# Wavelet token mixing, state-space scan and quantised gated feed-forward

A Trainium2 kernel in raw Bass, and a series of changes to it. Each change is traced through the code, then its result is given.

The kernel runs a wavelet token mixer, a state-space mixer and an 8-bit quantised gated feed-forward layer, with one hand-written instruction stream per engine and semaphores as the only order between engines. Its printed loops fix `R` at 8 and `TILES` at 6, so `NBLK` is 4, `NPAIR` is 8, `NT` is 5 and `NU` is 22. Gated products fill the 22 units of `act`, made by the vector engine or, for `POOL_UNITS`, by the pool engine; their maxima give one scale, and the scalar and vector engines round the units in `QUANT_ORDER` before the vector engine clamps them into `act_q`. The tensor engine then forms the down product of eight row pairs in eight PSUM banks, with the last tile reusing `bank[0]`. The vector engine scales each pair into one of four slots of `scaled`, the pool engine (for `POOL_PAIRS`) or the vector engine adds `h` into `res`, and the sync engine stores it.

## The inputs

The reference program's inputs, by name, type and shape:

~~~text
x: float32 [8, 256, 256, 1]
L0_tok_Wa: float32 [1024, 1]
L0_tok_ba: float32 [1]
L0_tok_Wd1: float32 [3072, 3]
L0_tok_bd1: float32 [3]
L0_tok_Wd2: float32 [12288, 3]
L0_tok_bd2: float32 [3]
L0_tok_Wd3: float32 [49152, 3]
L0_tok_bd3: float32 [3]
L0_attn_A: float32 [64]
L0_attn_Wb: float32 [256, 64]
L0_attn_bb: float32 [64]
L0_attn_Wc: float32 [64, 256]
L0_attn_bc: float32 [256]
L0_attn_Wd: float32 [256, 256]
L0_attn_bd: float32 [256]
L0_attn_Wdelta: float32 [256, 64]
L0_attn_bdelta: float32 [64]
L0_ffn_clip_x: float32 [1]
L0_ffn_clip_down: float32 [1]
L0_ffn_w_gate: float32 [704, 256]
L0_ffn_w_up: float32 [704, 256]
L0_ffn_w_down: float32 [256, 704]
~~~

## The kernel

This version passes the check below. Parts that the changes do not touch are left out, as marked.

~~~python
from contextlib import ExitStack
import concourse.bass as bass
from concourse import mybir
def build_tower(nc, x, dot_weights, mixer_weights, channel_params, row_params, gate_rows, up_rows, down_rows, out):
    fp32, bf16, i16 = mybir.dt.float32, mybir.dt.bfloat16, mybir.dt.int16
    ALU, ACT, AX = mybir.AluOpType, mybir.ActivationFunctionType, mybir.AxisListType
    ABSMAX = bass.bass_isa.ReduceOp.absmax
    P = 128
    IMAGES, T, C, _ = x.shape
    HALVES = 2
    B = IMAGES // HALVES
    S = P // B
    R = T // S
    CH = C // P
    HID = P // 2
    INTER = down_rows.shape[2] - HID
    NT = INTER // P
    REST = INTER - NT * P
    TILES = NT + 1
    BLK = 512
    NBLK = HALVES * P * R // BLK
    TPB = BLK // P
    PAIR = B // 2 * T
    QMAX = 127.0
    EPS = 1e-5
    NW = 10
    A_, V_, H_, D_ = range(4)
    REF_ORDER = (H_, V_, D_)
    with ExitStack() as ctx:
        def sb(name, shape, dt=fp32):
            return ctx.enter_context(nc.sbuf_tensor(name, shape, dt))
        def sem(name):
            return ctx.enter_context(nc.semaphore(name))
        class Arena:
            def __init__(self, name, floats):
                self.tensor, self.floats, self.at = sb(name, [P, floats]), floats, 0
# ... lines 37 to 49 left out
            def clear(self):
                self.at = 0
# ... lines 52 to 136 left out
        diag = sb("diag", [P, CH, P])
        dn_row = sb("dn_row", [P, C])
        out_row = sb("out_row", [P, C])
        sig = sb("sig", [P, 3, 2])
        xmax = sb("xmax", [P, 3])
# ... lines 142 to 148 left out
        xq = state_mem.take([P, HALVES, R, C], bf16, 2)
        xqT = state_mem.take([P, NBLK, CH, BLK], bf16, 2)
        NU = NBLK * NT + NBLK // 2
        SIL, UPS = 5, 2
        silu = state_mem.take([P, SIL, BLK])
        early.clear()
        act = early.take([P, NU, BLK])
        amax = sb("amax", [P, NU // 2])
        amaxg = sb("amaxg", [P, NU // 2])
        amax1 = sb("amax1", [P, 1])
        ascale = sb("ascale", [P, 1])
        ainv = sb("ainv", [P, 1])
        raw.clear()
        act_i = raw.take([P, NU, BLK], i16, 2)
        up_s = raw.take([P, UPS, BLK])
        middle.clear()
        act_q = middle.take([P, NU, BLK], bf16, 2)
        WARM = (14, 20, 31, 6)
        NPAIR = HALVES * R // 2
        state_mem.clear()
        scaled = state_mem.take([P, 4, 2 * C])
        early.clear()
        res = early.take([P, NPAIR, 2 * C])
        bank = [ctx.enter_context(nc.psum_tensor(f"bank{n}", [P, 512], fp32)) for n in range(8)]
        OWN = [4, 0]
        def own(half, k):
            return bank[OWN[half] + k]
        def xq_bank(k, c):
            n = 6 + c if k == 0 else 6 + (k + 1) % 2
            at = 0 if k == 0 else c * BLK
            return bank[n][:, :].bitcast(bf16)[:, at:at + BLK]
        def down_bank(n, i):
            return bank[0 if (n, i) == (NPAIR - 1, 1) else n]
        x_in = [sem(f"x_in{n}") for n in range(3)]
        wT_in = sem("wT_in")
# ... lines 184 to 196 left out
        delta_ready, rate_ready, bbar_ready = sem("delta_ready"), sem("rate_ready"), sem("bbar_ready")
        alog_ready, edn_ready, eup_ready, hT_ready = sem("alog_ready"), sem("edn_ready"), sem("eup_ready"), sem("hT_ready")
        mix_done, mix_added, bias3_ready = sem("mix_done"), sem("mix_added"), sem("bias3_ready")
        acol_a, acol_b, acol_ready = sem("acol_a"), sem("acol_b"), sem("acol_ready")
        winv_ready, wi_ready, wq_ready = sem("winv_ready"), sem("wi_ready"), sem("wq_ready")
        wqT_psum, wqT_ready = sem("wqT_psum"), sem("wqT_ready")
        diag_ready, dn_psum = sem("diag_ready"), sem("dn_psum")
        clip_e = sem("clip_e")
        xmax_ready, gmax_ready, xinv_ready = sem("xmax_ready"), sem("gmax_ready"), sem("xinv_ready")
        xqi_ready, gscale_ready = sem("xqi_ready"), sem("gscale_ready")
        xq_ready, xqT_psum, xqT_ready = sem("xq_ready"), sem("xqT_psum"), sem("xqT_ready")
        gate_done, up_done, silu_ready, act_ready = sem("gate_done"), sem("up_done"), sem("silu_ready"), sem("act_ready")
        amax_ready, amaxg_ready, ainv_ready = sem("amax_ready"), sem("amaxg_ready"), sem("ainv_ready")
        xqT_dve_ready, up_out, pool_act_ready = sem("xqT_dve_ready"), sem("up_out"), sem("pool_act_ready")
        acti_ready, actq_ready = sem("acti_ready"), sem("actq_ready")
        down_done, scaled_ready, res_ready = sem("down_done"), sem("scaled_ready"), sem("res_ready")
        dve_res_ready, stored = sem("dve_res_ready"), sem("stored")
        class Steps:
            def __init__(self, engine, semaphore):
                self.engine, self.semaphore, self.n = engine, semaphore, 0
            def mark(self, instruction):
                self.n += 1
                instruction.then_inc(self.semaphore, 1)
                return self.n
            def wait(self, n):
                self.engine.wait_ge(self.semaphore, n)
            def link(self, instruction):
                self.wait(self.mark(instruction))
        units = []
        for k in range(NBLK):
            units += [(t, k, None) for t in range(NT)]
            if k % 2:
                units.append((NT, k - 1, k))
        unit_of = {}
        for u, (t, k0, k1) in enumerate(units):
            unit_of[t, k0] = u
            if k1 is not None:
                unit_of[t, k1] = u
        UNITS_BY_BLOCK = [sum(1 for _, k0, k1 in units if max(k0, k1 or 0) <= k) for k in range(NBLK)]
        QUANT_ORDER, BLOCK_DONE = [], {}
        for k in range(NBLK):
            if k % 2 == 0:
                QUANT_ORDER.append(unit_of[NT, k])
            QUANT_ORDER += [unit_of[t, k] for t in range(NT)]
            BLOCK_DONE[k] = len(QUANT_ORDER)
        ROUND_ON_DVE = QUANT_ORDER[0:6:2] + QUANT_ORDER[6::3]
        POOL_PAIRS = (0, 1, 2, 3, 4)
        POOL_UNITS = (1, 3, 5, 7, 9, 11, 13, 15, 17, 19)
        def pool_units(n):
            return sum(1 for u in range(n) if u in POOL_UNITS)
        def dve_units(n):
            return n - pool_units(n)
        block = ctx.enter_context(nc.Block())
        @block.sync
        def _(sp_eng):
            xv = x.rearrange("(h b) (s r) c o -> h (b s) r (c o)", h=HALVES, s=S)
            sp_eng.dma_start(xt[:, 0, 0:R // 2, :], xv[0][:, 0:R // 2, :]).then_inc(x_in[0], 16)
            sp_eng.dma_start(xt[:, 0, R // 2:R, :], xv[0][:, R // 2:R, :]).then_inc(x_in[1], 16)
            sp_eng.dma_start(wT[:, :], dot_weights).then_inc(wT_in, 16)
            sp_eng.dma_start(xt[:, 1, :, :], xv[1]).then_inc(x_in[2], 16)
            sp_eng.dma_start(rows_in[:, :], row_params).then_inc(rows_sem, 16)
            sp_eng.dma_start(cols[:, :], channel_params).then_inc(col_in, 16)
            sp_eng.dma_start(wg_f[:, :, :], gate_rows).then_inc(gate_in, 16)
            sp_eng.dma_start(wu_f[:, :, :], up_rows).then_inc(up_in, 16)
            sp_eng.dma_start(wdn_f[:, :, :], down_rows).then_inc(down_in, 16)
            sp_eng.dma_start(mixer_w[:, :], mixer_weights).then_inc(mixer_in, 16)
            ov = out.rearrange("(h b) (s q r) c -> h q (b s) (r c)", h=HALVES, s=S, r=2)
            on_dve = 0
            for n in range(NPAIR):
                for cut in ((slice(0, 2 * C),) if n < NPAIR - 1 else (slice(0, C), slice(C, 2 * C))):
                    if n in POOL_PAIRS:
                        sp_eng.wait_ge(res_ready, POOL_PAIRS.index(n) + 1)
                    else:
                        on_dve += 1
                        sp_eng.wait_ge(dve_res_ready, on_dve)
                    sp_eng.dma_start(ov[n // (R // 2)][n % (R // 2)][:, cut], res[:, n, cut]).then_inc(stored, 16)
            sp_eng.wait_ge(stored, 16 * (NPAIR + 1))
        @block.gpsimd
        def _(pool):
            seq = Steps(pool, pool_seq)
            seq.mark(nc.gpsimd.memset(ident[:, :], 0.0))
            seq.link(nc.gpsimd.memset(ones[:, :], 1.0))
            nc.gpsimd.affine_select(out=ident[:, :], in_=ident[:, :], compare_op=ALU.not_equal, fill=1.0, base=0,
                                    pattern=[[-1, P]], channel_multiplier=1).then_inc(ident_ready, 1)
            seq.link(nc.gpsimd.affine_select(out=same_image[:, :], in_=ones[:, :], compare_op=ALU.is_ge, fill=0.0,
                                             base=0, pattern=[[-S, B], [0, S]], channel_multiplier=1))
            nc.gpsimd.affine_select(out=same_image[:, :], in_=same_image[:, :], compare_op=ALU.is_ge, fill=0.0,
                                    base=S - 1, pattern=[[S, B], [0, S]], channel_multiplier=-1).then_inc(pool_seq, 1)
            seq.n += 1
            seq.link(nc.gpsimd.memset(strip_mask[:, :, :], 0.0))
            for level, (lo, hi) in enumerate(((0, 3), (3, 6), (6, NW))):
                for b in range(B):
                    step = seq.mark(nc.gpsimd.affine_select(
                        out=strip_mask[:, lo:hi, :], in_=strip_mask[:, lo:hi, :], compare_op=ALU.not_equal,
                        fill=0.5 ** (level + 1), base=-S * b, pattern=[[0, hi - lo], [-1, S]], channel_multiplier=1))
                    seq.wait(step)
            seq.mark(nc.gpsimd.memset(minus_half[:, :], -0.5))
            for k, scale in enumerate((0.25, 0.0625, 0.015625, 0.015625)):
                seq.mark(nc.gpsimd.memset(level_scale[:, k:k + 1], scale))
            seq.mark(nc.gpsimd.memset(ones3[:, :], 1.0))
            seq.link(nc.gpsimd.memset(restart[:, :], 1.0))
            seq.link(nc.gpsimd.memset(restart[:, 0:PAIR:T], 0.0))
# ... lines 299 to 312 left out
            for k in range(3):
                seq.link(nc.gpsimd.tensor_scalar(bsel[:, k, :], bpart[:, k, :], row_of3[:, k:k + 1], None, ALU.mult))
            seq.link(nc.gpsimd.tensor_tensor(bsel[:, 0, :], bsel[:, 0, :], bsel[:, 1, :], ALU.add))
            nc.gpsimd.tensor_tensor(bias3[:, :], bsel[:, 0, :], bsel[:, 2, :], ALU.add).then_inc(bias3_ready, 1)
            def inverse_std(n):
                norm, half = divmod(n, HALVES)
                pool.wait_ge(var_ready, n + 1)
                nc.gpsimd.tensor_tensor(rstd[:, norm, half, :], var[:, norm, half, :], minus_half[:, :],
                                        ALU.pow).then_inc(rstd_ready, 1)
# ... lines 322 to 324 left out
            nc.gpsimd.partition_all_reduce(gmax[:, :], xmax[:, :], P, ABSMAX).then_inc(gmax_ready, 1)
            for m, u in enumerate(POOL_UNITS):
                pool.wait_ge(silu_ready, u + 1)
                pool.wait_ge(up_out, m + 1)
                nc.gpsimd.tensor_tensor(act[:, u, :], up_s[:, m % UPS, :], silu[:, u % SIL, :],
                                        ALU.mult).then_inc(pool_act_ready, 1)
            pool.wait_ge(amax_ready, NU // 2)
            nc.gpsimd.partition_all_reduce(amaxg[:, :], amax[:, :], P, ABSMAX).then_inc(amaxg_ready, 1)
            for n in POOL_PAIRS:
                half, g = divmod(n, R // 2)
                pool.wait_ge(scaled_ready, POOL_PAIRS.index(n) + 1)
                nc.gpsimd.tensor_tensor(res[:, n, :], scaled[:, n % 4, :],
                                        h[:, half, 2 * g:2 * g + 2, :].rearrange("p r c -> p (r c)"),
                                        ALU.add).then_inc(res_ready, 1)
        @block.tensor
        def _(pe):
            def transpose(dst, src, eye):
                return nc.tensor.transpose(dst, src, eye)
            def keep_warm(count, into):
                for _ in range(count):
                    nc.tensor.matmul(into[:, :], ident16[:, :], restart[:, 0:PAIR // 2].bitcast(bf16), start=True, stop=True)
            def bands_transposed(half):
                pieces = [band[0][:, half, b, r * P:(r + 1) * P] for b in REF_ORDER for r in range(4)]
                pieces += [band[1][:, half, b, :] for b in REF_ORDER]
                pieces += [band[2][:, half, :, :].rearrange("p b n -> p (b n)")]
                for n, piece in enumerate(pieces):
                    if n == 0:
                        pe.wait_ge(bands[half], 1)
# ... lines 353 to 359 left out
            def dots(half):
                lg = own(half, 0)
                pe.wait_ge(wT_in, 16)
                for b in range(3):
                    pe.wait_ge(bT_ready[half], b + 1)
                    for r in range(4):
                        nc.tensor.matmul(lg[:, 0:3 * S], bandT[:, half, 4 * b + r, :],
                                         wT1[:, b, :, r::4], start=(b + r == 0), stop=(b == 2 and r == 3))
                pe.wait_ge(bT_ready[half], 4)
                for b in range(3):
# ... lines 370 to 373 left out
            def logits(half):
                if half == 0:
                    pe.wait_ge(rows_sem, 16)
                    pe.wait_ge(consts, 1)
                pe.wait_ge(part_ready, half + 1)
                lz = own(half, 0)[:, NW * S:NW * S + NW]
                nc.tensor.matmul(lz, same_image[:, :], part[:, half, :], start=True, stop=False)
                nc.tensor.matmul(lz, ones[0:1, :], bias10, start=False, stop=True).then_inc(logits_done, 1)
            def ffn_weights_transposed():
                for n in range(36):
# ... lines 384 to 390 left out
                    if kind < 2:
                        src = (wg_q, wu_q)[kind][:, t, c * P:(c + 1) * P]
                    else:
                        src = wdn_q[:, c, t * P:(t + 1) * P]
                    dst = own(0, n // 8 % 4)[:, :].bitcast(bf16)[:, (n % 8) * P:(n % 8 + 1) * P]
# ... lines 396 to 404 left out
            def xn_transposed(half, g):
                for c in range(CH):
                    for i in range(4):
                        r = 4 * g + i
                        if half == 1 and r >= R - 2:
                            pe.wait_ge(xn_late_ready, r - R + 3)
                        else:
                            pe.wait_ge(xn_ready, half * R + r + 1)
                        last = transpose(own(half, 2 * g + c)[:, i * P:(i + 1) * P],
                                         xn[:, half, r, c * P:(c + 1) * P], ident[:, :])
                    last.then_inc(xnT_psum, 1)
            def projections(half):
                if half == 0:
                    pe.wait_ge(mixer_in, 16)
                pe.wait_ge(xnT_ready, 4 * half + 4)
                for k, w in enumerate((wdel_t, wb_t)):
                    for pair in range(2):
                        for c in range(CH):
                            last = nc.tensor.matmul(own(half, k)[pair * HID:(pair + 1) * HID, :], w[:, c, :],
                                                    xnT[:, half, c, pair * PAIR:(pair + 1) * PAIR],
                                                    start=(c == 0), stop=(c == CH - 1))
                    last.then_inc(proj_done, 1)
            MIX = [2, 3, 0, 1]
# ... lines 428 to 493 left out
            def down_tile(n, i, t, start, stop):
                k = 2 * n // TPB
                q = (2 * n + i) % TPB
                rows = slice(0, P) if t < NT else slice((k % 2) * REST, (k % 2 + 1) * REST)
                return nc.tensor.matmul(down_bank(n, i)[:, i * C:(i + 1) * C],
                                        act_q[rows, unit_of[t, k], q * P:(q + 1) * P], wdT[rows, t, :],
                                        start=start, stop=stop, skip_group_check=True)
            def down_first_block():
                for m, t in enumerate((NT, *range(NT))):
                    pe.wait_ge(actq_ready, m + 1)
                    for n in range(TPB // 2):
                        for i in range(2):
                            last = down_tile(n, i, t, start=(m == 0 and i == 0), stop=(m == NT))
                        if m == NT:
                            last.then_inc(down_done, 1)
            def down(n):
                pe.wait_ge(actq_ready, BLOCK_DONE[2 * n // TPB])
                for i in range(2):
                    if (n, i) == (NPAIR - 1, 1):
                        pe.wait_ge(scaled_ready, 1)
                    for t in range(TILES):
                        last = down_tile(n, i, t, start=(t == 0), stop=(t == NT))
                    if i == 1 or n == NPAIR - 1:
                        last.then_inc(down_done, 1)
            pe.wait_ge(ident_ready, 1)
            pe.wait_ge(x_in[0], 16)
# ... lines 520 to 557 left out
        def _(sc):
            seq = Steps(sc, act_seq)
            def coefficients():
                sc.wait_ge(col_in, 16)
                seq.mark(nc.scalar.activation(acol[:, 3:4], cols[:, 0:1], ACT.Relu))
                seq.link(nc.scalar.activation(acol[:, 0:1], cols[:, 0:1], ACT.Abs))
                seq.link(nc.scalar.activation(acol[:, 1:2], acol[:, 0:1], ACT.Exp, scale=-1.0))
                nc.scalar.activation(sig[:, 0, :], cols[:, 3:5], ACT.Exp, scale=-1.0).then_inc(clip_e, 1)
                nc.scalar.activation(acol[:, 2:3], acol[:, 1:2], ACT.Ln, bias=1.0).then_inc(acol_a, 1)
            def bands_out(half, groups):
                for g in groups:
                    sc.wait_ge(bT_psum[half], g + 1)
                    nc.scalar.activation(bandT[:, half, 4 * g:4 * g + 4, :].rearrange("p n q -> p (n q)"),
                                         own(half, g)[:, :], ACT.Copy).then_inc(bT_ready[half], 1)
            def softmax_exp(half):
                sc.wait_ge(z_ready, half + 1)
                nc.scalar.activation(ez[:, half, :], zc[:, half, :], ACT.Exp).then_inc(ez_ready, 1)
            def scale_vertical(half):
                sc.wait_ge(wts_ready, half + 1)
                for n in (2, 1, 0):
                    nc.scalar.activation(vband[n][:, half, :], band[n][:, half, V_, :], ACT.Copy,
                                         scale=wts[:, half, 3 * n + 1:3 * n + 2]).then_inc(v_ready, 1)
# ... lines 580 to 590 left out
            def ffn_weights_out(groups):
                for g in groups:
                    n = min(8, 36 - 8 * g)
                    sc.wait_ge(wqT_psum, g + 1)
                    nc.scalar.activation(wqT[:, 8 * g:8 * g + n, :].rearrange("p n q -> p (n q)"),
                                         own(0, g % 4)[:, :].bitcast(bf16)[:, 0:n * P], ACT.Copy).then_inc(wqT_ready, 1)
                if 4 in groups:
                    sc.wait_ge(dn_psum, 1)
                    nc.scalar.activation(dn_row[:, :], own(0, 1)[:, 0:C], ACT.Copy).then_inc(wqT_ready, 1)
            def normalise(norm, half, rows):
                sc.wait_ge(nmr_ready, norm * HALVES + half + 1)
                for r in rows:
                    nc.scalar.activation(xn[:, half, r, :], h[:, half, r, :], ACT.Identity,
                                         bias=nmr[:, norm, half, r:r + 1],
                                         scale=rstd[:, norm, half, r:r + 1]).then_inc(xn_ready, 1)
            def xn_out(half):
                for g in range(2):
                    for c in range(CH):
                        k = 2 * g + c
                        sc.wait_ge(xnT_psum, 4 * half + k + 1)
                        dst = xnT[:, half, c, :].rearrange("p (q r) -> p r q", r=R)[:, 4 * g:4 * g + 4, :]
                        nc.scalar.activation(dst, own(half, k)[:, :].rearrange("p (r q) -> p r q", r=4),
                                             ACT.Copy).then_inc(xnT_ready, 1)
            def softplus(half):
                sc.wait_ge(proj_done, 2 * half + 1)
                step = seq.mark(nc.scalar.activation(za[:, half, :], own(half, 0)[:, :], ACT.Abs, bias=cols[:, 2:3]))
                nc.scalar.activation(relu[:, half, :], own(half, 0)[:, :], ACT.Relu, bias=cols[:, 2:3]).then_inc(relu_ready, 1)
                seq.wait(step)
                seq.link(nc.scalar.activation(za[:, half, :], za[:, half, :], ACT.Exp, scale=-1.0))
                nc.scalar.activation(sp[:, half, :], za[:, half, :], ACT.Ln, bias=1.0).then_inc(sp_ready, 1)
            def decay_rate(half):
                sc.wait_ge(delta_ready, half + 1)
                if half == 0:
                    sc.wait_ge(acol_ready, 1)
                nc.scalar.activation(rate[:, :], delta[:, :], ACT.Copy, scale=acol[:, 4:5]).then_inc(rate_ready, 1)
            def decays(half):
                sc.wait_ge(alog_ready, half + 1)
                v = lambda t: t[:, half, :].rearrange("p (a t) -> p a t", t=T)
                nc.scalar.activation(v(edn)[:, :, 1:T], v(alog)[:, :, 0:T - 1], ACT.Exp, scale=-1.0).then_inc(edn_ready, 1)
                nc.scalar.activation(eup[:, half, :], alog[:, half, :], ACT.Exp).then_inc(eup_ready, 1)
# ... lines 631 to 658 left out
            def xq_out(k):
                sc.wait_ge(xqT_psum, k + 2)
                nc.scalar.activation(xqT[:, k, :, :].rearrange("p c t -> p (c t)"),
                                     bank[6 + (k + 1) % 2][:, :].bitcast(bf16), ACT.Copy).then_inc(xqT_ready, 1)
            sc.wait_ge(xinv_ready, 1)
            nc.scalar.activation(xq_i[:, 0, TPB:R, :], xn[:, 0, TPB:R, :], ACT.Copy, scale=xinv[:, :]).then_inc(xqi_ready, 1)
            sc.wait_ge(xqT_psum, 1)
            nc.scalar.activation(xqT[:, 0, 0, :], xq_bank(0, 0), ACT.Copy).then_inc(xqT_ready, 1)
# ... lines 667 to 686 left out
            for u in QUANT_ORDER:
                if u not in ROUND_ON_DVE:
                    nc.scalar.activation(act_i[:, u, :], act[:, u, :], ACT.Copy, scale=ainv[:, :]).then_inc(acti_ready, 1)
        @block.vector
        def _(dve):
            seq = Steps(dve, dve_seq)
            tt, ts, stt = nc.vector.tensor_tensor, nc.vector.tensor_scalar, nc.vector.scalar_tensor_tensor
            def analyse_level(n, half):
                rows, width = R >> n, C >> (n + 1)
                lh = lohi[n]
                if n == 0:
                    src = xt[:, half, :, :]
                    for q in range(2 if half == 0 else 1):
                        dve.wait_ge(x_in[q if half == 0 else 2], 16)
                        rr = slice(q * R // 2, (q + 1) * R // 2) if half == 0 else slice(0, R)
                        tt(lh[:, 0, rr, :], src[:, rr, 0::2], src[:, rr, 1::2], ALU.add)
                        step = seq.mark(tt(lh[:, 1, rr, :], src[:, rr, 0::2], src[:, rr, 1::2], ALU.subtract))
                else:
                    src = band[n - 1][:, half, A_, :].rearrange("p (r c) -> p r c", r=rows)
                    tt(lh[:, 0, :, :], src[:, :, 0::2], src[:, :, 1::2], ALU.add)
                    step = seq.mark(tt(lh[:, 1, :, :], src[:, :, 0::2], src[:, :, 1::2], ALU.subtract))
                seq.wait(step)
                dst = band[n][:, half, :, :].rearrange("p b (r c) -> p b r c", c=width)
                for op, lo in ((ALU.subtract, H_), (ALU.add, A_)):
# ... lines 711 to 714 left out
            def own_strips(half):
                if half == 0:
                    dve.wait_ge(consts, 1)
                    nc.vector.tensor_copy(ident16[:, :], ident[:, :])
                dve.wait_ge(dots_done, half + 1)
                seq.link(tt(picked[:, half, :, :].rearrange("p j s -> p (j s)"), own(half, 0)[:, 0:NW * S],
                            strip_mask[:, :, :].rearrange("p j s -> p (j s)"), ALU.mult))
                nc.vector.tensor_reduce(part[:, half, :], picked[:, half, :, :], AX.X, ALU.add).then_inc(part_ready, 1)
            def shifted_logits(half):
                dve.wait_ge(logits_done, half + 1)
                lz = own(half, 0)[:, NW * S:NW * S + NW]
                l9 = lz[:, 0:9].rearrange("p (l j) -> p l j", j=3)
                seq.mark(ts(zc[:, half, 9:10], lz[:, 9:10], -1.0, None, ALU.mult))
                seq.link(nc.vector.tensor_reduce(top[:, half, :], l9, AX.X, ALU.max))
                tt(zc[:, half, 0:9].rearrange("p (l j) -> p l j", j=3), l9,
                   top[:, half, :].unsqueeze(2).to_broadcast([P, 3, 3]), ALU.subtract).then_inc(z_ready, 1)
            def band_weights(half):
# ... lines 732 to 737 left out
                tt(wts[:, half, :].rearrange("p (l j) -> p l j", j=3), e9,
                   rscl[:, half, 0:3].unsqueeze(2).to_broadcast([P, 3, 3]), ALU.mult).then_inc(wts_ready, 1)
                dve.wait_ge(wts_ready, half + 1)
                seq.mark(ts(avg3[:, half, :], band[2][:, half, A_, :], rscl[:, half, 3:4], None, ALU.mult))
                seq.link(ts(wneg[:, half, :], wts[:, half, :], -1.0, None, ALU.mult))
            def synthesise_level(n, half):
# ... lines 744 to 751 left out
                for odd, w in enumerate((wts, wneg)):
                    step = seq.mark(stt(dst[:, 1, odd::2, :], bandv[:, D_, :, :], w[:, half, 3 * n + 2:3 * n + 3], vert,
                                        ALU.mult, ALU.add))
                seq.wait(step)
                full = rec[n] if n else h[:, half, :, :]
                tt(full[:, :, 0::2], dst[:, 0, :, :], dst[:, 1, :, :], ALU.add)
                seq.link(tt(full[:, :, 1::2], dst[:, 0, :, :], dst[:, 1, :, :], ALU.subtract))
            def moments(norm, half, n):
                return seq.mark(nc.vector.bn_stats(stats[:, norm, half, 2 * n:2 * n + 2, :].rearrange("p r k -> p (r k)"),
                                                   h[:, half, 2 * n:2 * n + 2, :].rearrange("p r c -> p c r")))
            def variances(norm, half, step):
                seq.wait(step)
                ts(var[:, norm, half, :], stats[:, norm, half, :, 2], 1.0 / C, EPS, ALU.mult, ALU.add).then_inc(var_ready, 1)
            def centre(norm, half):
                dve.wait_ge(rstd_ready, norm * HALVES + half + 1)
                stt(nmr[:, norm, half, :], stats[:, norm, half, :, 1], -1.0, rstd[:, norm, half, :],
                    ALU.mult, ALU.mult).then_inc(nmr_ready, 1)
            def normalise_rows(norm, rows):
                dve.wait_ge(nmr_ready, norm * HALVES + 2)
                for r in rows:
                    ts(xn[:, 1, r, :], h[:, 1, r, :], rstd[:, norm, 1, r:r + 1], nmr[:, norm, 1, r:r + 1], ALU.mult,
                       ALU.add).then_inc(xn_late_ready, 1)
            def small_coefficients():
                dve.wait_ge(acol_a, 1)
                seq.link(tt(acol[:, 4:5], acol[:, 2:3], acol[:, 3:4], ALU.add))
                ts(acol[:, 4:5], acol[:, 4:5], -1.0, None, ALU.mult).then_inc(acol_ready, 1)
                dve.wait_ge(clip_e, 1)
                seq.link(ts(sig[:, 1, :], sig[:, 0, :], 1.0, None, ALU.add))
                seq.link(nc.vector.reciprocal(sig[:, 2, :], sig[:, 1, :]))
                seq.link(ts(sig[:, 2, :], sig[:, 2, :], 1.0 / QMAX, None, ALU.mult))
            def weight_maxima(kind):
                if kind < 2:
                    dve.wait_ge((gate_in, up_in)[kind], 16)
                    src = (wg_f, wu_f)[kind][:, :, :]
                    dst = wabs[:, kind, :]
                else:
                    dve.wait_ge(down_in, 16)
                    src, dst = wdn_f[:, :, 0:INTER], wabs[:, 2, 0:CH]
                return seq.mark(nc.vector.tensor_reduce(dst, src, AX.X, ALU.max, apply_absolute_value=True))
            def weight_scales(step):
                seq.wait(step)
                for kind, n in ((0, TILES), (1, TILES), (2, CH)):
                    step = seq.mark(ts(wscale[:, kind, 0:n], wabs[:, kind, 0:n], 1.0 / QMAX, None, ALU.mult))
                seq.wait(step)
                for kind, n in ((0, TILES), (1, TILES), (2, CH)):
                    last = nc.vector.reciprocal(winv[:, kind, 0:n], wscale[:, kind, 0:n])
                last.then_inc(winv_ready, 1)
                for c in range(CH):
                    last = ts(diag[:, c, :], ident[:, :], wscale[:, 2, c:c + 1], None, ALU.mult)
                last.then_inc(diag_ready, 1)
            def clamp_weights(kind):
                dve.wait_ge(wi_ready, kind + 1)
                src, dst = ((wg_i, wg_q), (wu_i, wu_q), (wdn_i, wdn_q))[kind]
                ts(dst[:, :, :], src[:, :, :], QMAX, -QMAX - 1.0, ALU.min, ALU.max).then_inc(wq_ready, 1)
            def state_inputs(half):
                dve.wait_ge(sp_ready, half + 1)
# ... lines 808 to 811 left out
                stt(bbar[:, half, :], own(half, 1)[:, :], cols[:, 1:2], delta[:, :],
                    ALU.add, ALU.mult).then_inc(bbar_ready, 1)
                dve.wait_ge(rate_ready, half + 1)
                seq.link(nc.vector.tensor_tensor_scan(csum[:, :], restart[:, :], rate[:, :], 0.0,
                                                      ALU.mult, ALU.add))
                ts(alog[:, half, :], csum[:, :], -20.0, 20.0, ALU.max, ALU.min).then_inc(alog_ready, 1)
            def state(half):
                dve.wait_ge(edn_ready, half + 1)
                dve.wait_ge(bbar_ready, half + 1)
                seq.link(tt(bsh[:, :], bbar[:, half, :], edn[:, half, :], ALU.mult))
                seq.link(nc.vector.tensor_tensor_scan(hs[:, :], restart[:, :], bsh[:, :], 0.0,
                                                      ALU.mult, ALU.add))
                dve.wait_ge(eup_ready, half + 1)
                tt(hT[:, half, :], eup[:, half, :], hs[:, :], ALU.mult).then_inc(hT_ready, 1)
            def add_mix(half, pairs):
                for n in pairs:
                    dve.wait_ge(mix_done, half * R // 2 + n + 1)
                    rows = h[:, half, 2 * n:2 * n + 2, :].rearrange("p r c -> p (r c)")
                    tt(rows, own(half, (2, 3, 0, 1)[n])[:, :], rows, ALU.add).then_inc(mix_added, 1)
                    dve.wait_ge(mix_added, half * R // 2 + n + 1)
                    step = moments(1, half, n)
                return step
            def maximum(half, k, rows):
                return nc.vector.tensor_reduce(xmax[:, k:k + 1], xn[:, half, rows, :].rearrange("p r c -> p (r c)"), AX.X,
                                               ALU.max, apply_absolute_value=True)
# ... lines 837 to 880 left out
            dve.wait_ge(xn_ready, (HALVES + 1) * R - 2)
            maximum(0, 0, slice(0, R)).then_inc(xmax_ready, 1)
            centre(1, 1)
            normalise_rows(1, range(R // 2, R))
            dve.wait_ge(xn_late_ready, 2 + R // 2)
            maximum(1, 1, slice(R // 2, R)).then_inc(xmax_ready, 1)
            dve.wait_ge(xn_ready, (HALVES + 1) * R - 2 + R // 2)
            maximum(1, 2, slice(0, R // 2)).then_inc(xmax_ready, 1)
            dve.wait_ge(gmax_ready, 1)
            seq.link(tt(gmax1[:, :], gmax[:, 0:1], gmax[:, 1:2], ALU.max))
            seq.link(stt(xscale[:, :], gmax1[:, :], gmax[:, 2:3], sig[:, 2, 0:1], ALU.max, ALU.mult))
            nc.vector.reciprocal(xinv[:, :], xscale[:, :]).then_inc(xinv_ready, 1)
            dve.wait_ge(xinv_ready, 1)
            def quantise_input(k):
                half, g = divmod(k, R // TPB)
                rows = slice(g * TPB, (g + 1) * TPB)
                if k == 1:
                    dve.wait_ge(xqi_ready, 1)
                else:
                    seq.link(ts(xq_i[:, half, rows, :], xn[:, half, rows, :], xinv[:, 0:1], None, ALU.mult))
                ts(xq[:, half, rows, :], xq_i[:, half, rows, :], QMAX, -QMAX - 1.0, ALU.min, ALU.max).then_inc(xq_ready, 1)
            quantise_input(0)
            ts(gscale[:, :, :], wscale[:, 0:2, :], xscale[:, 0:1], None, ALU.mult).then_inc(gscale_ready, 1)
            quantise_input(1)
            dve.wait_ge(xqT_psum, 2)
            nc.vector.tensor_copy(xqT[:, 0, 1, :], xq_bank(0, 1)).then_inc(xqT_dve_ready, 1)
            dve.wait_ge(gscale_ready, 1)
            quantise_input(2)
            def pair_maximum(m):
                dve.wait_ge(act_ready, dve_units(2 * m + 2))
                if pool_units(2 * m + 2):
                    dve.wait_ge(pool_act_ready, pool_units(2 * m + 2))
                nc.vector.tensor_reduce(amax[:, m:m + 1], act[:, 2 * m:2 * m + 2, :].rearrange("p a t -> p (a t)"),
                                        AX.X, ALU.max, apply_absolute_value=True).then_inc(amax_ready, 1)
            for u, (t, k0, k1) in enumerate(units):
                if u not in POOL_UNITS:
                    dve.wait_ge(silu_ready, u + 1)
                    dve.wait_ge(up_done, u + 1)
                    stt(act[:, u, :], bank[2 * (u % 3) + 1][:, :], gscale[:, 1, t:t + 1], silu[:, u % SIL, :],
                        ALU.mult, ALU.mult).then_inc(act_ready, 1)
                if u == 0:
                    quantise_input(3)
                    dve.wait_ge(xqT_psum, 3)
                    nc.vector.tensor_copy(xqT[:, 1, :, :].rearrange("p c t -> p (c t)"),
                                          bank[6][:, :].bitcast(bf16)).then_inc(xqT_dve_ready, 1)
                if u % 2 and u >= 3:
                    pair_maximum(u // 2 - 1)
            pair_maximum(NU // 2 - 1)
            dve.wait_ge(amaxg_ready, 1)
            seq.link(nc.vector.tensor_reduce(amax1[:, :], amaxg[:, :], AX.X, ALU.max))
            seq.link(tt(ascale[:, :], amax1[:, :], sig[:, 2, 1:2], ALU.mult))
            nc.vector.reciprocal(ainv[:, :], ascale[:, :]).then_inc(ainv_ready, 1)
            dve.wait_ge(ainv_ready, 1)
            def clamp(u):
                ts(act_q[:, u, :], act_i[:, u, :], QMAX, -QMAX - 1.0, ALU.min, ALU.max).then_inc(actq_ready, 1)
            def residual(n, first, tiles):
                half, g = divmod(n, R // 2)
                cut = slice(first * C, (first + tiles) * C)
                rows = h[:, half, 2 * g:2 * g + 2, :].rearrange("p r c -> p (r c)")[:, cut]
                step = tt(scaled[:, n % 4, cut].rearrange("p (i c) -> p i c", i=tiles),
                          down_bank(n, first)[:, cut].rearrange("p (i c) -> p i c", i=tiles),
                          out_row[:, :].unsqueeze(1).to_broadcast([P, tiles, C]), ALU.mult)
                if n in POOL_PAIRS:
                    step.then_inc(scaled_ready, 1)
                else:
                    seq.link(step)
                    step = tt(res[:, n, cut], scaled[:, n % 4, cut], rows, ALU.add)
                    step.then_inc(dve_res_ready, 1)
            def slot_free(n):
                if n >= 4 and n - 4 in POOL_PAIRS:
                    dve.wait_ge(res_ready, POOL_PAIRS.index(n - 4) + 1)
            def scaled_pair(n):
                dve.wait_ge(down_done, n + 1)
                slot_free(n)
                residual(n, 0, 2)
            rounded, on_act = {}, 0
            for m, u in enumerate(QUANT_ORDER + [None]):
                if u in ROUND_ON_DVE:
                    rounded[u] = seq.mark(ts(act_i[:, u, :], act[:, u, :], ainv[:, 0:1], None, ALU.mult))
                if m:
                    v = QUANT_ORDER[m - 1]
                    if v in rounded:
                        seq.wait(rounded[v])
                    else:
                        on_act += 1
                        dve.wait_ge(acti_ready, on_act)
                    clamp(v)
                    if m == BLOCK_DONE[0]:
                        seq.link(ts(out_row[:, :], dn_row[:, :], ascale[:, 0:1], None, ALU.mult))
                    for n in range(TPB // 2):
                        if m == BLOCK_DONE[NBLK - 2] + 2 * n:
                            scaled_pair(n)
            for n in range(TPB // 2, NPAIR - 1):
                scaled_pair(n)
            dve.wait_ge(down_done, NPAIR)
            slot_free(NPAIR - 1)
            residual(NPAIR - 1, 0, 1)
            dve.wait_ge(down_done, NPAIR + 1)
            residual(NPAIR - 1, 1, 1)
def laid_out(i):
    import numpy as np
    P, C, HID = 128, 256, 64
    w3, w2, w1 = (np.asarray(i[f"L0_tok_Wd{k}"]) for k in (3, 2, 1))
    level1 = w3.reshape(3, P, P, 3).transpose(2, 0, 3, 1).reshape(P, -1)
    level2 = w2.reshape(3, 32, P, 3).transpose(2, 0, 3, 1).reshape(P, -1)
    level3 = np.zeros((4, 32, 4, 32), np.float32)
    level3[0, :, 3, :] = np.asarray(i["L0_tok_Wa"]).reshape(32, 32).T
    for k, band in enumerate((2, 1, 3)):
        level3[band, :, 0:3, :] = w1.reshape(3, 32, 32, 3)[k].transpose(1, 2, 0)
    dot_weights = np.concatenate([level1, level2, level3.reshape(P, -1)], 1)
    def by_channel(w):
        return np.asarray(w).reshape(2, P, -1).transpose(1, 0, 2).reshape(P, -1)
    mixer_weights = np.concatenate([by_channel(i["L0_attn_Wdelta"]), by_channel(i["L0_attn_Wb"]),
                                    by_channel(i["L0_attn_Wd"]), np.tile(np.asarray(i["L0_attn_Wc"]), (2, 1))], 1)
    per_channel = [np.tile(np.asarray(i[n]), P // len(i[n]))
                   for n in ("L0_attn_A", "L0_attn_bb", "L0_attn_bdelta", "L0_ffn_clip_x", "L0_ffn_clip_down")]
    rows = [np.asarray(i[n]) for n in ("L0_attn_bc", "L0_attn_bd", "L0_tok_bd3", "L0_tok_bd2", "L0_tok_bd1", "L0_tok_ba")]
    def by_tile(w):
        w = np.asarray(w)
        return np.concatenate([w, w[-HID:]]).reshape(-1, P, C).transpose(1, 0, 2)
    down = np.asarray(i["L0_ffn_w_down"])
    down = np.concatenate([down, down[:, -HID:]], 1).reshape(2, P, -1).transpose(1, 0, 2)
    return {"x": np.asarray(i["x"]), "dot_weights": dot_weights, "mixer_weights": mixer_weights,
            "channel_params": np.stack(per_channel, 1), "row_params": np.tile(np.concatenate(rows), (3, 1)),
            "gate_rows": by_tile(i["L0_ffn_w_gate"]), "up_rows": by_tile(i["L0_ffn_w_up"]), "down_rows": down}
def kernel(**inputs):
    import numpy as np
    import concourse.bacc as bacc
    from concourse.bass_utils import run_bass_kernel_spmd
    nc = bacc.Bacc("TRN2", target_bir_lowering=False, num_devices=1)
    arrays, args = {}, []
    for name, a in laid_out(inputs).items():
        a = np.ascontiguousarray(a)
        arrays[f"in_{name}"] = a
        args.append(nc.dram_tensor(f"in_{name}", a.shape, mybir.dt.from_np(a.dtype), kind="ExternalInput").ap())
    shape = inputs["x"].shape[:3]
    args.append(nc.dram_tensor("out", shape, mybir.dt.float32, kind="ExternalOutput").ap())
    build_tower(nc, *args)
    return run_bass_kernel_spmd(nc, [arrays], core_ids=[0]).results[0]["out"]
~~~

## The check

Each version is built for the chip and then run in the instruction-level simulator with its race detector on. The run must end, and the outputs must be finite and agree with the reference within bounds. A version can fail by a data race (a PSUM bank conflict among them), a semaphore race, a deadlock, NaN or inf, wrong values, a read of memory that it has not written, or a refusal by the build. The simulator fills memory that was never written with NaN and refuses most reads of bytes that still belong to an earlier tile.

## Change 1, to the kernel above

~~~diff
--- before.py
+++ after.py
@@ -239,7 +239,7 @@
                 QUANT_ORDER.append(unit_of[NT, k])
             QUANT_ORDER += [unit_of[t, k] for t in range(NT)]
             BLOCK_DONE[k] = len(QUANT_ORDER)
-        ROUND_ON_DVE = QUANT_ORDER[0:6:2] + QUANT_ORDER[6::3]
+        ROUND_ON_DVE = QUANT_ORDER[0:6:2] + QUANT_ORDER[7::5]
         POOL_PAIRS = (0, 1, 2, 3, 4)
         POOL_UNITS = (1, 3, 5, 7, 9, 11, 13, 15, 17, 19)
         def pool_units(n):
@@ -923,9 +923,10 @@
                     dve.wait_ge(xqT_psum, 3)
                     nc.vector.tensor_copy(xqT[:, 1, :, :].rearrange("p c t -> p (c t)"),
                                           bank[6][:, :].bitcast(bf16)).then_inc(xqT_dve_ready, 1)
-                if u % 2 and u >= 3:
-                    pair_maximum(u // 2 - 1)
-            pair_maximum(NU // 2 - 1)
+                if u % 2 == 0 and u >= 4:
+                    pair_maximum(u // 2 - 2)
+            for m in (NU // 2 - 2, NU // 2 - 1):
+                pair_maximum(m)
             dve.wait_ge(amaxg_ready, 1)
             seq.link(nc.vector.tensor_reduce(amax1[:, :], amaxg[:, :], AX.X, ALU.max))
             seq.link(tt(ascale[:, :], amax1[:, :], sig[:, 2, 1:2], ALU.mult))
@@ -946,12 +947,10 @@
                     seq.link(step)
                     step = tt(res[:, n, cut], scaled[:, n % 4, cut], rows, ALU.add)
                     step.then_inc(dve_res_ready, 1)
-            def slot_free(n):
+            def scaled_pair(n):
+                dve.wait_ge(down_done, n + 1)
                 if n >= 4 and n - 4 in POOL_PAIRS:
                     dve.wait_ge(res_ready, POOL_PAIRS.index(n - 4) + 1)
-            def scaled_pair(n):
-                dve.wait_ge(down_done, n + 1)
-                slot_free(n)
                 residual(n, 0, 2)
             rounded, on_act = {}, 0
             for m, u in enumerate(QUANT_ORDER + [None]):
@@ -973,7 +972,6 @@
             for n in range(TPB // 2, NPAIR - 1):
                 scaled_pair(n)
             dve.wait_ge(down_done, NPAIR)
-            slot_free(NPAIR - 1)
             residual(NPAIR - 1, 0, 1)
             dve.wait_ge(down_done, NPAIR + 1)
             residual(NPAIR - 1, 1, 1)
~~~

The change gives `ROUND_ON_DVE` a sparser tail, runs `pair_maximum` later for columns 0 to 8, and folds `slot_free` into `scaled_pair`, dropping its separate call for the last pair. Two things are to be checked: whether every column of `amax` is still written once after its two units of `act`, and whether the pool engine has finished reading pair `NPAIR - 5` from `scaled` before `residual(NPAIR - 1, 0, 1)` writes that slot.

The loop over `units` runs `u` from 0 to 21, and `if u % 2 == 0 and u >= 4:` holds at 4, 6, up to 20, giving `m` from 0 to 8. The loop after it adds 9 and 10. Column `m` waits for `dve_units(2 * m + 2)` and `pool_units(2 * m + 2)`, which together count every unit below `2 * m + 2`. All 11 columns are written once, after their units.

`scaled` is indexed `n % 4`, so pair 7 writes slot 3, which the pool engine reads for pair 3 before raising `res_ready` to 4. The guard now exists only in `scaled_pair`, called for `n` up to 6, and its largest count is `POOL_PAIRS.index(2) + 1`, which is 3. Between `scaled_pair(6)` and `residual(NPAIR - 1, 0, 1)` stands only `dve.wait_ge(down_done, NPAIR)`, raised by `down`, which does not wait on `res_ready`.

The Trainium skill (Trainium Architecture — The Big Picture) says engines synchronise only through semaphores. The vector engine can overwrite slot 3 while pair 3 is still being read there, which is a data race.

Verdict: it fails with a data race.

Result: the version failed with a data race.

~~~text
RaceCondition: Single-core race (core 0)
WRITE(state_mem) without proper synchronization with prior op READ(state_mem) which is Pool instruction #71, but this WRITE is only synchronized with Pool instructions through #70.
Prior Instruction I-234 :  PL TensorTensor wait:S[scaled_ready]>=4 out=[dt.float32@early_set+1536:[[14208, 128], [1, 512]]] in=[dt.float32@state_mem_set+1536:[[11264, 128], [1, 512]], dt.float32@h0_set+1536:[[4096, 128], [1, 512]]] op=AluOpType.add  update:S[res_ready]++1
Current Instruction I-1659 : DVE TensorTensor wait:S[down_done]>=8 out=[dt.float32@state_mem_set+1536:[[11264, 128], [1, 256]]] in=[dt.float32@bank7_set:[[512, 128], [1, 256]], dt.float32@out_row_set:[[256, 128], [1, 256]]] op=AluOpType.mult  update:S[dve_seq]++1
~~~

## Change 2, to the kernel above

~~~diff
--- before.py
+++ after.py
@@ -923,9 +923,10 @@
                     dve.wait_ge(xqT_psum, 3)
                     nc.vector.tensor_copy(xqT[:, 1, :, :].rearrange("p c t -> p (c t)"),
                                           bank[6][:, :].bitcast(bf16)).then_inc(xqT_dve_ready, 1)
-                if u % 2 and u >= 3:
-                    pair_maximum(u // 2 - 1)
-            pair_maximum(NU // 2 - 1)
+                if u % 2 == 0 and u >= 4:
+                    pair_maximum(u // 2 - 2)
+            for m in (NU // 2 - 2, NU // 2 - 1):
+                pair_maximum(m)
             dve.wait_ge(amaxg_ready, 1)
             seq.link(nc.vector.tensor_reduce(amax1[:, :], amaxg[:, :], AX.X, ALU.max))
             seq.link(tt(ascale[:, :], amax1[:, :], sig[:, 2, 1:2], ALU.mult))
@@ -933,6 +934,19 @@
             dve.wait_ge(ainv_ready, 1)
             def clamp(u):
                 ts(act_q[:, u, :], act_i[:, u, :], QMAX, -QMAX - 1.0, ALU.min, ALU.max).then_inc(actq_ready, 1)
+            rounded, on_act, clamped = {}, 0, 0
+            for m, u in enumerate(QUANT_ORDER + [None]):
+                if u in ROUND_ON_DVE:
+                    rounded[u] = seq.mark(ts(act_i[:, u, :], act[:, u, :], ainv[:, 0:1], None, ALU.mult))
+                if m:
+                    v = QUANT_ORDER[m - 1]
+                    if v in rounded:
+                        seq.wait(rounded[v])
+                    else:
+                        on_act += 1
+                        dve.wait_ge(acti_ready, on_act)
+                    clamp(v)
+            seq.link(ts(out_row[:, :], dn_row[:, :], ascale[:, 0:1], None, ALU.mult))
             def residual(n, first, tiles):
                 half, g = divmod(n, R // 2)
                 cut = slice(first * C, (first + tiles) * C)
@@ -946,34 +960,12 @@
                     seq.link(step)
                     step = tt(res[:, n, cut], scaled[:, n % 4, cut], rows, ALU.add)
                     step.then_inc(dve_res_ready, 1)
-            def slot_free(n):
+            for n in range(NPAIR):
+                dve.wait_ge(down_done, n + 1)
                 if n >= 4 and n - 4 in POOL_PAIRS:
                     dve.wait_ge(res_ready, POOL_PAIRS.index(n - 4) + 1)
-            def scaled_pair(n):
-                dve.wait_ge(down_done, n + 1)
-                slot_free(n)
-                residual(n, 0, 2)
-            rounded, on_act = {}, 0
-            for m, u in enumerate(QUANT_ORDER + [None]):
-                if u in ROUND_ON_DVE:
-                    rounded[u] = seq.mark(ts(act_i[:, u, :], act[:, u, :], ainv[:, 0:1], None, ALU.mult))
-                if m:
-                    v = QUANT_ORDER[m - 1]
-                    if v in rounded:
-                        seq.wait(rounded[v])
-                    else:
-                        on_act += 1
-                        dve.wait_ge(acti_ready, on_act)
-                    clamp(v)
-                    if m == BLOCK_DONE[0]:
-                        seq.link(ts(out_row[:, :], dn_row[:, :], ascale[:, 0:1], None, ALU.mult))
-                    for n in range(TPB // 2):
-                        if m == BLOCK_DONE[NBLK - 2] + 2 * n:
-                            scaled_pair(n)
-            for n in range(TPB // 2, NPAIR - 1):
-                scaled_pair(n)
-            dve.wait_ge(down_done, NPAIR)
-            slot_free(NPAIR - 1)
+                if n < NPAIR - 1:
+                    residual(n, 0, 2)
             residual(NPAIR - 1, 0, 1)
             dve.wait_ge(down_done, NPAIR + 1)
             residual(NPAIR - 1, 1, 1)
~~~

The change delays `pair_maximum`, finishes all rounding and clamping before any residual work, and replaces `scaled_pair` and `slot_free` with one loop over the pairs. Two things are to be checked: whether the last pair still waits on `down_done` and `res_ready` before its slot of `scaled` is written, and whether the tensor engine's waits on `actq_ready` and `scaled_ready` can all be met in the new order.

The loop `for n in range(NPAIR):` runs to `n = 7`. There it waits for `down_done` 8 and, since pair 3 is in `POOL_PAIRS`, for `res_ready` 4, and `if n < NPAIR - 1:` skips the body. `residual(NPAIR - 1, 0, 1)` follows and writes slot 3 of `scaled`. `res_ready` 4 means the pool engine has finished pair 3 in that slot, and `down_done` 8 means tile 0 of pair 7 is complete in `bank[7]`. Both are covered.

The 22 clamps wait on `acti_ready` and the vector engine's own `dve_seq`, neither raised by the tensor engine, so `actq_ready` reaches 22, the value of `BLOCK_DONE[3]`. The tensor engine raises `down_done` to 8 before its only wait on `scaled_ready`: 2 in the first block, 5 for pairs 2 to 6, 1 for tile 0 of pair 7. `residual(0, 0, 2)` needs `down_done` 1 and raises `scaled_ready`, so tile 1 follows and makes 9.

`pair_maximum` covers columns 0 to 8 in the loop and 9 and 10 after it, the 11 the pool engine awaits.

Verdict: it passes the check.

Result: the version passed the check.

## Change 3, to the kernel above

This one passes the check and is taken as given; a later change starts from it.

~~~diff
--- before.py
+++ after.py
@@ -239,9 +239,9 @@
                 QUANT_ORDER.append(unit_of[NT, k])
             QUANT_ORDER += [unit_of[t, k] for t in range(NT)]
             BLOCK_DONE[k] = len(QUANT_ORDER)
-        ROUND_ON_DVE = QUANT_ORDER[0:6:2] + QUANT_ORDER[6::3]
+        ROUND_ON_DVE = QUANT_ORDER[0:6:2] + QUANT_ORDER[7::5]
         POOL_PAIRS = (0, 1, 2, 3, 4)
-        POOL_UNITS = (1, 3, 5, 7, 9, 11, 13, 15, 17, 19)
+        POOL_UNITS = (3, 6, 8, 10, 12, 14, 16, 18)
         def pool_units(n):
             return sum(1 for u in range(n) if u in POOL_UNITS)
         def dve_units(n):
~~~

## Change 4, to the kernel above

~~~diff
--- before.py
+++ after.py
@@ -239,8 +239,8 @@
                 QUANT_ORDER.append(unit_of[NT, k])
             QUANT_ORDER += [unit_of[t, k] for t in range(NT)]
             BLOCK_DONE[k] = len(QUANT_ORDER)
-        ROUND_ON_DVE = QUANT_ORDER[0:6:2] + QUANT_ORDER[6::3]
-        POOL_PAIRS = (0, 1, 2, 3, 4)
+        ROUND_ON_DVE = QUANT_ORDER[0:6:2] + QUANT_ORDER[7::5]
+        POOL_PAIRS = (0, 1, 2, 3)
         POOL_UNITS = (1, 3, 5, 7, 9, 11, 13, 15, 17, 19)
         def pool_units(n):
             return sum(1 for u in range(n) if u in POOL_UNITS)
~~~

The change gives `ROUND_ON_DVE` a sparser tail and takes pair 4 out of `POOL_PAIRS`, so the vector engine adds that pair's residual. Two things are to be checked: whether the sync engine's counts on `res_ready` and `dve_res_ready` match the increments made for each pair, and whether every slot of `scaled` is released by its previous reader before pairs 4 to 7 rewrite it.

`POOL_PAIRS` now holds 0 to 3. `residual` raises `scaled_ready` four times for them, and the pool engine awaits 1 to 4 and raises `res_ready` four times. The sync engine awaits `res_ready` 1 to 4 for those pairs. For the rest, `on_dve` runs 1, 2, 3 for pairs 4, 5, 6 and 4, 5 for the two cuts of pair 7. The vector engine raises `dve_res_ready` once for each of pairs 4 to 6 and twice for pair 7, five in all, so the counts match.

Pairs 0 to 3 fill slots 0 to 3 of `scaled`, and pairs 4 to 7 rewrite them once. `slot_free` waits for `res_ready` 1, 2, 3 and 4 before those rewrites, pair 7 through `slot_free(NPAIR - 1)`, so each previous reader has finished. Pair 4's own reader is the vector engine behind `seq.link(step)`, and no later pair uses slot 0.

The sparser tail puts 6 units on the vector engine and 16 on the scalar engine. Both test `ROUND_ON_DVE` while walking `QUANT_ORDER`, so `acti_ready` still counts in clamp order.

Verdict: it passes the check.

Result: the version passed the check.

## Change 5, to the kernel above

~~~diff
--- before.py
+++ after.py
@@ -239,7 +239,7 @@
                 QUANT_ORDER.append(unit_of[NT, k])
             QUANT_ORDER += [unit_of[t, k] for t in range(NT)]
             BLOCK_DONE[k] = len(QUANT_ORDER)
-        ROUND_ON_DVE = QUANT_ORDER[0:6:2] + QUANT_ORDER[6::3]
+        ROUND_ON_DVE = QUANT_ORDER[0:6:2] + QUANT_ORDER[7::5]
         POOL_PAIRS = (0, 1, 2, 3, 4)
         POOL_UNITS = (1, 3, 5, 7, 9, 11, 13, 15, 17, 19)
         def pool_units(n):
@@ -923,9 +923,10 @@
                     dve.wait_ge(xqT_psum, 3)
                     nc.vector.tensor_copy(xqT[:, 1, :, :].rearrange("p c t -> p (c t)"),
                                           bank[6][:, :].bitcast(bf16)).then_inc(xqT_dve_ready, 1)
-                if u % 2 and u >= 3:
-                    pair_maximum(u // 2 - 1)
-            pair_maximum(NU // 2 - 1)
+                if u % 2 == 0 and u >= 4:
+                    pair_maximum(u // 2 - 2)
+            for m in (NU // 2 - 2, NU // 2 - 1):
+                pair_maximum(m)
             dve.wait_ge(amaxg_ready, 1)
             seq.link(nc.vector.tensor_reduce(amax1[:, :], amaxg[:, :], AX.X, ALU.max))
             seq.link(tt(ascale[:, :], amax1[:, :], sig[:, 2, 1:2], ALU.mult))
~~~

The change gives `ROUND_ON_DVE` a sparser tail and runs `pair_maximum` later for columns 0 to 8, on even units, with two calls after the loop. Two things are to be checked: whether the calls cover each of the `NU // 2` columns of `amax` exactly once, and whether the `acti_ready` count awaited before each `clamp` corresponds to the unit of `act_i` that the scalar engine has just written.

`NU // 2` is 11. The test `if u % 2 == 0 and u >= 4:` holds for the nine even units 4 to 20 and passes `u // 2 - 2`, which runs 0 to 8. The loop `for m in (NU // 2 - 2, NU // 2 - 1):` adds 9 and 10, so each column is written once. Column `m` needs units up to `2 * m + 1`; inside the loop that is `u - 3`, already issued by the vector engine or awaited through `pool_act_ready`. The last call awaits 12 vector units and 10 pool units, all 22. `amax_ready` reaches the 11 that the pool engine awaits.

`ROUND_ON_DVE` is now 10, 1, 3, 6, 11, 16. The scalar engine walks `QUANT_ORDER` and rounds the other 16 units, beginning 0, 2, 4, 5, 7, and raises `acti_ready` once after each. The vector engine walks the same list and adds one to `on_act` exactly where `v` is not in `rounded`, so its first counts 1 to 5 belong to 0, 2, 4, 5, 7 and the last, 16, to unit 20. Each `clamp` therefore follows the write of its own unit of `act_i`.

Verdict: it passes the check.

Result: the version passed the check.

## Change 6, on top of change 3

~~~diff
--- before.py
+++ after.py
@@ -973,7 +973,6 @@
             for n in range(TPB // 2, NPAIR - 1):
                 scaled_pair(n)
             dve.wait_ge(down_done, NPAIR)
-            slot_free(NPAIR - 1)
             residual(NPAIR - 1, 0, 1)
             dve.wait_ge(down_done, NPAIR + 1)
             residual(NPAIR - 1, 1, 1)
~~~

The change removes the call `slot_free(NPAIR - 1)` that stood before the last pair's first `residual`. Two things are to be checked: whether the two `down_done` waits cover the finished sums in both banks that the last pair reads, and whether something else orders the pool engine's read of pair `NPAIR - 5` in `scaled` before `residual(NPAIR - 1, 0, 1)` writes the same slot.

`down_first_block` raises `down_done` twice, `down` raises it once for each of pairs 2 to 6, and pair 7 raises it once per tile. Count 8 therefore marks tile 0 of pair 7 in `bank[7]`, and count 9 marks tile 1, which `down_bank` places in `bank[0]`. The waits for `NPAIR` and `NPAIR + 1` stand before the two reads, so both sums are finished.

`scaled` is indexed `n % 4`. Pairs 3 and 7 share slot 3, and pair 3 is in `POOL_PAIRS`: the pool engine reads `scaled[:, 3, :]` once `scaled_ready` is 4 and raises `res_ready` to 4 when done. The vector engine's waits on `res_ready` come from `scaled_pair(4)`, `scaled_pair(5)` and `scaled_pair(6)`, for counts 1, 2 and 3. Count 3 shows only that pairs 0, 1 and 2 are finished. `down_done` comes from the tensor engine, whose matmuls here wait on `actq_ready` and once on `scaled_ready` 1, so it carries nothing about pair 3.

`residual(NPAIR - 1, 0, 1)` can thus write the first `C` columns of slot 3 while the pool engine is reading them, which is a data race.

Verdict: it fails with a data race.

Result: the version failed with a data race.

~~~text
RaceCondition: Single-core race (core 0)
WRITE(state_mem) without proper synchronization with prior op READ(state_mem) which is Pool instruction #69, but this WRITE is only synchronized with Pool instructions through #68.
Prior Instruction I-228 :  PL TensorTensor wait:S[scaled_ready]>=4 out=[dt.float32@early_set+1536:[[14208, 128], [1, 512]]] in=[dt.float32@state_mem_set+1536:[[11264, 128], [1, 512]], dt.float32@h0_set+1536:[[4096, 128], [1, 512]]] op=AluOpType.add  update:S[res_ready]++1
Current Instruction I-1652 : DVE TensorTensor wait:S[down_done]>=8 out=[dt.float32@state_mem_set+1536:[[11264, 128], [1, 256]]] in=[dt.float32@bank7_set:[[512, 128], [1, 256]], dt.float32@out_row_set:[[256, 128], [1, 256]]] op=AluOpType.mult  update:S[dve_seq]++1
~~~

## Change 7, on top of change 5

~~~diff
--- before.py
+++ after.py
@@ -239,7 +239,7 @@
                 QUANT_ORDER.append(unit_of[NT, k])
             QUANT_ORDER += [unit_of[t, k] for t in range(NT)]
             BLOCK_DONE[k] = len(QUANT_ORDER)
-        ROUND_ON_DVE = QUANT_ORDER[0:6:2] + QUANT_ORDER[7::5]
+        ROUND_ON_DVE = QUANT_ORDER[0:6:2] + QUANT_ORDER[6::3]
         POOL_PAIRS = (0, 1, 2, 3, 4)
         POOL_UNITS = (1, 3, 5, 7, 9, 11, 13, 15, 17, 19)
         def pool_units(n):
~~~

The change sets the tail of `ROUND_ON_DVE` back to every third entry of `QUANT_ORDER`, keeping the later `pair_maximum` calls. Two things are to be checked: whether the scalar and vector engines together round each unit once, with `acti_ready` and `seq` waits matching before `clamp`, and whether every read of `act` for rounding is finished before `res`, which shares its memory, is written.

`ROUND_ON_DVE` becomes 10, 1, 3, 5, 8, 11, 14, 17, 20, nine units. The scalar engine takes the other 13, in the order 0, 2, 4, 6, 7, 9, 21, 12, 13, 15, 16, 18, 19. The vector engine walks the same `QUANT_ORDER`; for a unit of its own it waits with `seq.wait(rounded[v])`, and for any other it raises `on_act` by one and awaits that count of `acti_ready`. The 22 units are each rounded once, and each `clamp` follows its own rounding.

`BLK` is 512 and `2 * C` is 512, so the eight pairs of `res` cover units 0 to 7 of `act`. The first writer of `res` is the pool engine after `scaled_ready` 1, which comes from `scaled_pair(0)` at `m == 17`. Units 0 to 7 are entries 1 to 8 of `QUANT_ORDER`, so their roundings were awaited before then, with `acti_ready` already at 10. Their maxima were read earlier still, before `amaxg_ready`. Roundings still to come touch units 16 to 20 only.

The maxima cover columns 0 to 8 in the loop and 9 and 10 after it.

Verdict: it passes the check.

Result: the version passed the check.
